# A change to a kernel

A Trainium2 kernel in raw Bass. Each change is traced through the code before it is run; then its result is given, and at the end why.

## The inputs

From the reference program:

~~~python
kernel_name = 'mk_vit_tower_d1_tok_img768_r4_28b017'
~~~

The reference program's inputs, by name, type and shape:

~~~text
x: float32 [64, 3, 224, 224]
L0_tok_W: float32 [192, 768]
L0_tok_b: float32 [192]
L0_tok_class_token: float32 [1, 192]
L0_tok_pos_embed: float32 [197, 192]
L0_attn_w_q: float32 [8, 192, 96]
L0_attn_w_k: float32 [8, 192, 96]
L0_attn_w_v: float32 [8, 192, 96]
L0_attn_w_o: float32 [8, 96, 192]
L0_attn_rel_emb: float32 [8, 199, 96, 1]
L0_ffn_qkv_w: float32 [192, 2304]
L0_ffn_qkv_b: float32 [2304]
L0_ffn_q_norm_w: float32 [64]
L0_ffn_q_norm_b: float32 [64]
L0_ffn_k_norm_w: float32 [64]
L0_ffn_k_norm_b: float32 [64]
L0_ffn_wg_w: float32 [192, 10]
L0_ffn_wg0_w: float32 [192, 2]
L0_ffn_wg1_w: float32 [192, 2]
L0_ffn_proj_w: float32 [768, 192]
L0_ffn_proj_b: float32 [192]
~~~

## The kernel

This version passes the check below. Parts that the changes do not touch are left out, as marked.

~~~python
from contextlib import ExitStack
import concourse.bass as bass
from concourse import mybir
ALU = mybir.AluOpType
ACT = mybir.ActivationFunctionType
AX = mybir.AxisListType
F32 = mybir.dt.float32
F32R = mybir.dt.float32r
IMAGES, CHANNELS, SIDE = 64, 3, 224
GRID = 14
PATCH = SIDE // GRID
DIM = 192
PATCHES = GRID * GRID
SEQ = PATCHES + 1
AH, AD = 8, 96
FH, FD = 12, 64
SHARED = 2
ROUTED = FH - SHARED
TOPK = 2
MAX_DIST = 100
LN_EPS = 1e-5
FLT_EPS = 1.1920929e-07
TILES = 2
HALF = PATCHES // TILES
ROWS = HALF + 1
COLS = TILES * ROWS
KEYS = (ROWS, HALF)
TILE_AT = (slice(0, ROWS), slice(ROWS, COLS))
PW = PATCH // 2
TOK_K = CHANNELS * PATCH
QK_W = 2 * FH * FD
V_W = FH * FD
GATES_W = 2 + SHARED + ROUTED
W1_W = 3 * AH * AD
W2_W = QK_W + V_W + GATES_W
CHUNK = 512
VCHUNK = 384
HEADS = AH + FH
AG, FG = AH // 2, FH // 2
LAG = 3
FILL = {
# ... lines 42 to 44 left out
    15: [("v1", 0, 0)], 16: [("v1", 0, 1)], 17: [("v1", 1, 0)], 18: [("v1", 1, 1)], 19: [("qk2", 0, 0)],
}
EARLY = [("qk2", 0, 0)]
PREP = {s: ("qk1", s + 1) for s in range(AH - 1)}
PREP |= {AH - 1 + 2 * j: ("ft", j) for j in range(FG)}
PREP |= {10: ("x1t",), 16: ("x2t",), HEADS - 1: ("qk1", 0)}
BANK_ORDER = [u for s in range(HEADS) for u in FILL.get(s, []) + ([PREP[s]] if s in PREP else [])]
assert len(BANK_ORDER) % 2 == 0
BANK_USES = len(BANK_ORDER) // 2
BANK_USE = {name: n for n, name in enumerate(BANK_ORDER)}
V2_ORDER = [name[1:] for name in BANK_ORDER if name[0] == "v2"]
DVE_STEPS = 50
class Turn:
    def __init__(self, k, parity, half, att, ffn, tok, proj, before):
        self.k, self.p, self.half = k, parity, half
        self.att, self.ffn, self.tok, self.proj = att, ffn, tok, proj
        self.before = before
    def has(self, name):
        if name[0] in ("tok", "x1t", "v1") or name == ("qk1", 0):
            return self.tok
        if name[0] in ("qk1", "out", "x2t") or name in EARLY:
            return self.att
        return self.proj if name[0] == "proj" else self.ffn
    def head(self, g):
        if g < 0:
            return self.before.head(g + HEADS) if self.before else None
        return self.att if g < AH else self.ffn
def turns_before():
    t = Turn(-1, 1, 0, False, False, True, False, None)
    yield t
    t = Turn(0, 0, 0, True, False, True, False, t)
    yield t
    yield Turn(1, 1, 0, True, True, True, False, t)
def loop_turn(it, p):
    full = Turn(None, None, None, True, True, True, True, None)
    return Turn(it * 2 + (2 + p), p, it + 1, True, True, True, True, full)
LOOPS = (IMAGES - 4) // 2
def turns_after():
    t = Turn(None, None, None, True, True, True, True, None)
    for k in range(2 + 2 * LOOPS, IMAGES + 2):
        t = Turn(k, k % 2, k // 2, k < IMAGES, k <= IMAGES, k < IMAGES - 1, True, t)
        yield t
LAST_STEP = 12
def steps_of(t):
    last = isinstance(t.k, int) and t.k == IMAGES + 1
    return range(LAST_STEP + 1 if last else HEADS)
class Steps:
    def __init__(self, sem, base=0):
        self.sem, self.base, self.n = sem, base, 0
    def mark(self, ins):
        ins.then_inc(self.sem, 1)
        self.n += 1
    def value(self):
        return self.base + self.n
def vit_kernel(nc, x, tok_w, tok_b, cls, pos, w_q, w_k, w_v, w_o, rel_emb, qkv_w, qkv_b,
               qn_w, qn_b, kn_w, kn_b, wg, wg0, wg1, proj_w, proj_b, out):
    ext_w = 2 * (SEQ - 1) + 1
    dist_dram = nc.dram_tensor("dist_ext", (AH, SEQ, ext_w), F32, kind="Internal").ap()
    with ExitStack() as ctx:
        def sb(name, shape, dt=F32):
            return ctx.enter_context(nc.sbuf_tensor(name, shape, dt))
        def ps(name, shape):
            return ctx.enter_context(nc.psum_tensor(name, shape, F32))
        def sem(name):
            return ctx.enter_context(nc.semaphore(name))
        ident = sb("ident", [128, 128])
# ... lines 111 to 121 left out
        aff = sb("aff", [128, 4])
        ximg = sb("ximg", [2 * TOK_K, GRID, SIDE])
        h0 = [sb(f"h0_{p}", [ROWS, TILES, DIM]) for p in range(2)]
        h1 = sb("h1", [ROWS, TILES, DIM])
        h1b = [sb(f"h1b{p}", [ROWS, TILES, DIM]) for p in range(2)]
        osb = [sb(f"osb{p}", [ROWS, TILES, DIM]) for p in range(2)]
        xn = [sb(f"xn{n}", [ROWS, TILES, DIM + 64]) for n in (1, 2)]
        xh = [sb(f"xh{n}", [128, 2, COLS], F32R) for n in (1, 2)]
        xl = [sb(f"xl{n}", [128, COLS], F32R) for n in (1, 2)]
        values = sb("values", [128, 2, TILES * V_W])
        v1, v2 = (values[0:ROWS, n, :].rearrange("p (t e) -> p t e", t=TILES) for n in range(2))
        qkt = [sb(f"qkt{i}", [AD, 2, COLS]) for i in range(2)]
        logits = [sb(f"logits{i}", [ROWS, TILES, COLS]) for i in range(2)]
        prob = [sb(f"prob{i}", [ROWS, TILES, COLS]) for i in range(4)]
        negmax = [sb(f"negmax{i}", [ROWS, 2 * TILES]) for i in range(4)]
        psumr = [sb(f"rowsum{i}", [ROWS, TILES]) for i in range(4)]
# ... lines 138 to 143 left out
        sq_full = sb("sq", [128, QK_W])
        sq = sq_full[0:ROWS, :]
        ss = sb("ss", [ROWS, TILES, 2 * FH])
        qz = [[sb(f"qz{i}{a}", [128, COLS]) for a in range(2)] for i in range(2)]
        kt = [sb(f"kt{i}", [128, COLS]) for i in range(2)]
        bn = [sb(f"bn{n}", [ROWS, TILES, 6]) for n in (1, 2)]
        mv = [sb(f"mv{n}", [ROWS, TILES, 2]) for n in (1, 2)]
        var = [sb(f"var{n}", [ROWS, TILES]) for n in (1, 2)]
# ... lines 152 to 170 left out
        bank_s = [ps(f"bank_s{i}", [128, 512]) for i in range(2)]
# ... lines 172 to 195 left out
        s_var, s_rstd, s_xn, s_xhi, s_xlo = (
            [sem(f"s_{what}{n}") for n in (1, 2)] for what in ("var", "rstd", "xn", "xhi", "xlo"))
# ... lines 198 to 200 left out
        s_score = sem("s_score")
        s_logit = sem("s_logit")
        s_max = sem("s_max")
        s_exp = sem("s_exp")
        s_rec = sem("s_rec")
        s_prob = sem("s_prob")
        s_pt = sem("s_pt")
# ... lines 208 to 218 left out
        s_glog = sem("s_glog")
        s_gexp = sem("s_gexp")
        s_ft = sem("s_ft")
        s_fk = sem("s_fk")
        s_osb = sem("s_osb")
        s_out = [sem(f"s_out{p}") for p in range(2)]
        def ev(img, per_image, n):
            return img * per_image + n + 1
        def head_ev(t, g):
            return (t.k + 1) * HEADS + (g + 2)
        def pair_ev(t, u):
            return (t.k + 1) * (HEADS // 2) + (u + 2)
        def pass_over(eng, sem_, value):
            eng.wait_ge(sem_, value - 1)
            eng.sem_inc(sem_, 1)
        def q_bank(name):
            return bank_q[BANK_USE[name] % 2]
        def q_full(eng, t, name):
            n = BANK_USE[name]
            eng.wait_ge(s_q_full[n % 2], (t.k + 1) * BANK_USES + (n // 2 + 1))
        def q_wait_free(eng, t, name):
            n = BANK_USE[name]
            value = (t.k + 1) * BANK_USES + n // 2
            if not isinstance(value, int) or value > 0:
                eng.wait_ge(s_q_free[n % 2], value)
        def q_filled(ins, name):
            ins.then_inc(s_q_full[BANK_USE[name] % 2], 1)
        def q_free(eng, name, done, value):
            eng.wait_ge(done, value)
            eng.sem_inc(s_q_free[BANK_USE[name] % 2], 1)
        block = ctx.enter_context(nc.Block())
        x_rows = x.rearrange("n c (i r) w -> n c r i w", r=PATCH)
        N_MISC = 4 + 2 + 2 + 1 + 8 + 2 + AH + FG
        N_ZEROED = 3 + 7 + 4
        @block.sync
        def _(sp):
            def load_w1(dst_rows, src_rows):
                n = src_rows.stop - src_rows.start
                for k, w in enumerate((w_q, w_k, w_v)):
                    for dst, at in dst_rows:
                        o = dst[at:at + n, k * AH * AD:(k + 1) * AH * AD].rearrange("e (h d) -> e h d", h=AH)
                        sp.dma_start(o, w[:, src_rows, :].rearrange("h e d -> e h d")).then_inc(s_stage1, 16)
# ... lines 261 to 303 left out
            def load_x(img):
                for g in range(2):
                    for c in range(CHANNELS):
                        part = slice(g * TOK_K + c * PATCH, g * TOK_K + (c + 1) * PATCH)
                        w = SIDE - g * PW
                        src = x_rows[img, c, :, :, g * PW:SIDE] if isinstance(img, int) else \
                            x_rows[bass.ds(img, 1), c, :, :, g * PW:SIDE].rearrange("n r i w -> (n r) i w")
                        sp.dma_start(ximg[part, :, 0:w], src).then_inc(s_x, 16)
# ... lines 312 to 315 left out
            def turn(t):
                if t.proj:
                    img = t.k - 2
                    sp.wait_ge(s_osb, ev(img, TILES, 1) + 1)
                    at = (lambda a, b: out[img, a:b, :]) if isinstance(img, int) else \
                        (lambda a, b: out[bass.ds(img, 1), a:b, :].rearrange("n s e -> (n s) e"))
                    o = osb[t.p]
                    sp.dma_start(at(1, ROWS), o[0:HALF, 0, :]).then_inc(s_out[t.p], 16)
                    sp.dma_start(at(0, 1), o[HALF:ROWS, 0, :]).then_inc(s_out[t.p], 16)
                    sp.dma_start(at(ROWS, SEQ), o[0:HALF, 1, :]).then_inc(s_out[t.p], 16)
                if t.tok and not (isinstance(t.k, int) and t.k + 2 >= IMAGES):
                    q_full(sp, t, ("tok", 1))
                    load_x(t.k + 2)
# ... lines 329 to 338 left out
        def _(pe):
# ... lines 340 to 350 left out
            r1 = 2 * MAX_DIST - 1 - 128
            nc.tensor.transpose(bank_s[0][0:AH, 0:128], rel_sum[:, 0, :], ident[:, :]).then_inc(s_rel_t, 1)
            nc.tensor.transpose(bank_s[1][0:AH, 0:r1], rel_sum[0:r1, 1, :], ident[0:r1, 0:r1]).then_inc(s_rel_t, 1)
            def embed(bank, r):
                for w in range(PW):
                    cols = ximg[:, r * 7:(r + 1) * 7, :].rearrange("k i (j w) -> k i j w", w=PATCH)[:, :, :, w]
                    ins = nc.tensor.matmul(bank[0:HALF, 0:DIM], cols, wtok[:, w, :],
                                           start=(w == 0), stop=(w == PW - 1))
                return ins
            def transpose_x(bank, n):
                for t in range(TILES):
                    nc.tensor.transpose(bank[:, t * ROWS:(t + 1) * ROWS], xn[n][:, t, 0:128], ident[0:ROWS, 0:ROWS])
                    ins = nc.tensor.transpose(bank[:, COLS + t * ROWS:COLS + (t + 1) * ROWS],
                                              xn[n][:, t, 128:256], ident[0:ROWS, 0:ROWS])
                return ins
            def terms(n, w):
                hi_a, lo_a, hi_c, lo_c = w
                return [(xh[n][:, 0, :], lo_a), (xl[n][:, :], hi_a), (xh[n][:, 1, :], lo_c),
                        (xh[n][:, 1, :], hi_c), (xh[n][:, 0, :], hi_a)]
            def rows_by(bank_out, n, w, t, cols):
                tt = terms(n, w)
                for i, (a, b) in enumerate(tt):
                    ins = nc.tensor.matmul(bank_out, a[:, TILE_AT[t]], b[:, cols], start=(i == 0), stop=(i == len(tt) - 1))
                return ins
# ... lines 375 to 435 left out
            def fill_or_pass(t, name):
                if t.has(name):
                    fill(t, name)
                else:
                    q_wait_free(pe, t, name)
                    pe.sem_inc(s_q_full[BANK_USE[name] % 2], 1)
                    pe.sem_inc(s_q_free[BANK_USE[name] % 2], 1)
            def score(t, g):
                if not t.head(g):
                    return pass_over(pe, s_score, head_ev(t, g))
                if AH > g - 2 >= 0 and t.att:
                    pe.wait_ge(s_logit, ev(t.k, AH, g - 2))
                else:
                    pe.wait_ge(s_exp, head_ev(t, g - 2))
                if g < AH:
                    pe.wait_ge(s_qkt, ev(t.k, AH, g))
                    q, k = qkt[g % 2][:, 0, :], qkt[g % 2][:, 1, :]
                else:
                    j = (g - AH) // 2
                    pe.wait_ge(s_fk, ev(t.k - 1, FG, j))
                    q, k = qz[j % 2][g % 2], kt[j % 2][:, :]
                for r in range(TILES):
                    ins = nc.tensor.matmul(bank_s[g % 2][0:ROWS, r * COLS:(r + 1) * COLS], q[:, TILE_AT[r]], k,
                                           start=True, stop=True)
                ins.then_inc(s_score, 1)
            def transpose_p(t, g):
                if t.head(g) is None:
                    return None
                if not t.head(g):
                    return pass_over(pe, s_pt, head_ev(t, g))
                pe.wait_ge(s_prob, head_ev(t, g))
                pe.wait_ge(s_pte[g % 2], pair_ev(t, g // 2 - 1))
                for kt_ in range(TILES):
                    for r in range(TILES):
                        ins = nc.tensor.transpose(
                            bank_t[g % 2][0:ROWS, kt_ * COLS + r * ROWS:kt_ * COLS + (r + 1) * ROWS],
                            prob[g % 4][:, r, TILE_AT[kt_]], ident[0:ROWS, 0:ROWS])
                ins.then_inc(s_pt, 1)
            def mix(t, g):
                if t.head(g) is None:
                    return None
                if not t.head(g):
                    return pass_over(pe, s_pv, head_ev(t, g))
                pe.wait_ge(s_pte[g % 2], pair_ev(t, g // 2))
                u = g // 2
                if g % 2 == 0:
                    pe.wait_ge(s_ctx, pair_ev(t, u - 2))
                bank = bank_c[u % 2]
                gg = g % HEADS
                if gg < AH:
                    o, v = bank[0:AD, (g % 2) * COLS:(g % 2 + 1) * COLS], v1
                    cols = slice(gg * AD, (gg + 1) * AD)
                    if gg == 0:
                        pe.wait_ge(s_v1, ev(t.k, 4, 3))
                else:
                    f = gg - AH
                    o, v = bank[(f % 2) * 64:(f % 2) * 64 + 64, 0:COLS], v2
                    cols = slice(f * FD, (f + 1) * FD)
                    if f == 0:
                        pe.wait_ge(s_v2, ev(t.k - 1, 4, 3))
                for kt_ in range(TILES):
                    n = KEYS[kt_]
                    ins = nc.tensor.matmul(o, v[0:n, kt_, cols], probt[g % 2][0:n, kt_, :],
                                           start=(kt_ == 0), stop=(kt_ == 1))
                ins.then_inc(s_pv, 1)
            def turn(t):
                for s in steps_of(t):
                    for name in FILL.get(s, []):
                        fill_or_pass(t, name)
                    transpose_p(t, s - LAG)
                    mix(t, s - LAG - 1)
                    if s in PREP:
                        fill_or_pass(t, PREP[s])
                    score(t, s)
            for s in (s_score, s_pt, s_pv):
                pe.sem_inc(s, 1)
# ... lines 512 to 521 left out
        def _(act):
            def split_weights(tiles, first, n):
                for i, st in enumerate((stage_a, stage_c)):
                    act.wait_ge(s_staged, first + i + 1)
                    nc.scalar.activation(tiles[2 * i][:, :], st[:, 0:n], ACT.Copy).then_inc(s_whi, 1)
# ... lines 527 to 540 left out
            def split_hi(t, name, n):
                q_full(act, t, name)
                nc.scalar.activation(xh[n][:, :, :].rearrange("p a n -> p (a n)"), q_bank(name)[:, 0:2 * COLS],
                                     ACT.Copy).then_inc(s_xhi[n], 1)
            def qk_copy(t, h):
                name = ("qk1", h)
                img = t.k + 1 if h == 0 else t.k
                q_full(act, t, name)
                act.wait_ge(s_score, head_ev(t, h - 2 if h >= 2 else AH - 1 if h == 0 else -1))
                nc.scalar.activation(qkt[h % 2][:, :, :].rearrange("p a n -> p (a n)"),
                                     q_bank(name)[0:AD, 0:2 * COLS], ACT.Copy).then_inc(s_qkt, 1)
                q_free(act, name, s_qkt, ev(img, AH, h))
            def turned(t, j):
                name = ("ft", j)
                q_full(act, t, name)
                act.wait_ge(s_score, head_ev(t, AH + 2 * (j - 2) + 1 if j >= 2 else -1))
                bank = q_bank(name)
                for a in range(2):
                    r = slice(64 * a, 64 * a + 64)
                    ins = nc.scalar.activation(qz[j % 2][a][r, :], bank[r, 0:COLS], ACT.Identity,
                                               bias=aff[r, 1:2], scale=aff[r, 0:1])
                ins.then_inc(s_ft, 1)
            def exps(t, g):
                if not t.head(g):
                    return pass_over(act, s_exp, head_ev(t, g))
                act.wait_ge(s_max, head_ev(t, g))
                act.wait_ge(s_pt, head_ev(t, g - 4))
                for r in range(TILES):
                    a = logits[g % 2][:, r, 0:SEQ] if g < AH else bank_s[g % 2][0:ROWS, r * COLS:r * COLS + SEQ]
                    ins = nc.scalar.activation(prob[g % 4][:, r, 0:SEQ], a, ACT.Exp,
                                               bias=negmax[g % 4][:, r:r + 1],
                                               accum_out=psumr[g % 4][:, r:r + 1])
                ins.then_inc(s_exp, 1)
            def pt_copy(t, g):
                if g % 2 or t.head(g) is None:
                    return None
                if not t.head(g):
                    return pass_over(act, s_pte[0], pair_ev(t, g // 2))
                act.wait_ge(s_pt, head_ev(t, g))
                act.wait_ge(s_pv, head_ev(t, g - 2))
                nc.scalar.activation(probt[0][:, :, :].rearrange("p a n -> p (a n)"),
                                     bank_t[0][0:ROWS, 0:2 * COLS], ACT.Copy).then_inc(s_pte[0], 1)
            def ctx_copy(t, u):
                if t.head(2 * u) is None:
                    return None
                if not t.head(2 * u):
                    return pass_over(act, s_ctx, pair_ev(t, u))
                act.wait_ge(s_pv, head_ev(t, 2 * u + 1))
                uu = u % (HEADS // 2)
                if uu < AG:
                    nc.scalar.activation(ctx1[:, 2 * uu:2 * uu + 2, :].rearrange("p a n -> p (a n)"),
                                         bank_c[u % 2][0:AD, 0:2 * COLS], ACT.Copy).then_inc(s_ctx, 1)
                else:
                    nc.scalar.activation(ctx2[:, uu - AG, :], bank_c[u % 2][:, 0:COLS],
                                         ACT.Copy).then_inc(s_ctx, 1)
            def squares(t, r):
                act.wait_ge(s_qk2, ev(t.k - 1, 6, r * 3 + 2))
                if r == 1:
                    act.wait_ge(s_ss, ev(t.k - 1, TILES, 0))
                nc.scalar.activation(sq[:, :], qk2[:, r, :], ACT.Square).then_inc(s_sq, 1)
            def turn(t):
                for s in steps_of(t):
                    if s % 2 == 0:
                        ctx_copy(t, (s - LAG - 3) // 2)
                    pt_copy(t, s - LAG)
                    if s in PREP and t.has(PREP[s]):
                        name = PREP[s]
                        if name[0] == "qk1":
                            qk_copy(t, name[1])
                        elif name[0] == "ft":
                            turned(t, name[1])
                        else:
                            split_hi(t, name, 0 if name[0] == "x1t" else 1)
                    exps(t, s)
                    if t.ffn and s in (1, 3):
                        squares(t, s // 2)
                    if t.ffn and s == 6:
                        act.wait_ge(s_glog, t.k)
                        nc.scalar.activation(gexp[:, :, 0:GATES_W], glog[:, :, 0:GATES_W],
                                             ACT.Exp).then_inc(s_gexp, 1)
# ... lines 621 to 630 left out
        def _(dve):
            chain = Steps(s_dve)
            def step(ins):
                chain.mark(ins)
                return ins
            def ready(apart=False):
                dve.wait_ge(s_dve, chain.value())
                if apart:
                    dve.sem_inc(s_apart, 1)
# ... lines 640 to 664 left out
            def split_weights(tiles, first, n):
                for i, st in enumerate((stage_a, stage_c)):
                    dve.wait_ge(s_whi, first + i + 1)
                    for half in range(2):
                        cols = slice(half * (n // 2), (half + 1) * (n // 2))
                        nc.vector.tensor_tensor(tiles[2 * i + 1][:, cols], st[:, cols],
                                                tiles[2 * i][:, cols].bitcast(F32), ALU.subtract).then_inc(s_wlo, 1)
# ... lines 672 to 692 left out
            def statistics(h, n):
                for r in range(TILES):
                    step(nc.vector.bn_stats(bn[n][:, r, :], h[:, r, :]))
                ready(apart=True)
                for r in range(TILES):
                    step(nc.vector.bn_aggr(mv[n][:, r, :], bn[n][:, r, :]))
                ready()
                nc.vector.tensor_scalar(var[n][:, :], mv[n][:, :, 1], LN_EPS, None, ALU.add).then_inc(s_var[n], 1)
            def normalise(h, n, img):
                dve.wait_ge(s_rstd[n], img + 1)
                for r in range(TILES):
                    step(nc.vector.tensor_scalar(xn[n][:, r, 0:DIM], h[:, r, :], mv[n][:, r, 0:1],
                                                 rstd[n][:, r:r + 1], ALU.subtract, ALU.mult))
                ready()
                nc.vector.tensor_copy(xn[n][:, :, DIM:], xn[n][:, :, 128:DIM]).then_inc(s_xn[n], 1)
            def split_lo(t, name, n, img):
                dve.wait_ge(s_xhi[n], img + 1)
                bank = q_bank(name)
                step(nc.vector.tensor_tensor(xl[n][:, :], bank[:, 0:COLS], xh[n][:, 0, :].bitcast(F32), ALU.subtract))
                nc.vector.tensor_tensor(xh[n][64:128, 1, :], bank[64:128, COLS:2 * COLS],
                                        xh[n][64:128, 1, :].bitcast(F32), ALU.subtract).then_inc(s_xlo[n], 1)
                q_free(dve, name, s_xlo[n], img + 1)
            def by_tile(bank, rows, n):
                return bank[0:rows, 0:TILES * n].rearrange("p (t e) -> p t e", t=TILES)
            two = lambda a: a[:, :, 0:4].rearrange("p t (s n) -> p t s n", s=2)
# ... lines 718 to 737 left out
            def v_copy(t, name):
                _, r, c = name
                q_full(dve, t, name)
                if (r, c) == (0, 0):
                    dve.wait_ge(s_pv, head_ev(t, AH - 1))
                nc.vector.tensor_copy(v1[:, r, c * VCHUNK:(c + 1) * VCHUNK],
                                      q_bank(name)[0:ROWS, 0:VCHUNK]).then_inc(s_v1, 1)
                q_free(dve, name, s_v1, ev(t.k + 1, 4, r * 2 + c))
            def turned_keys(t, j):
                name = ("ft", j)
                dve.wait_ge(s_ft, ev(t.k - 1, FG, j))
                dve.wait_ge(s_score, head_ev(t, AH + 2 * (j - 2) + 1 if j >= 2 else -1))
                nc.vector.tensor_scalar(kt[j % 2][:, :], q_bank(name)[:, COLS:2 * COLS], aff[:, 2:3], aff[:, 3:4],
                                        ALU.mult, ALU.add).then_inc(s_fk, 1)
                q_free(dve, name, s_fk, ev(t.k - 1, FG, j))
            def variance(t, r):
                dve.wait_ge(s_sq, ev(t.k - 1, TILES, r))
                nc.vector.reduce_sum(ss[:, r, :], sq[:, :].rearrange("p (h d) -> p h d", d=FD),
                                     AX.X).then_inc(s_ss, 1)
                dve.wait_ge(s_ss, ev(t.k - 1, TILES, r))
                nc.vector.tensor_scalar(ss[:, r, :], ss[:, r, :], 1.0 / FD, LN_EPS, ALU.mult,
                                        ALU.add).then_inc(s_qvar, 1)
            def normalise_qk(t, r):
                dve.wait_ge(s_qrstd, ev(t.k - 1, TILES, r))
                view = qk2[:, r, :].rearrange("p (h d) -> p h d", d=FD)
                nc.vector.tensor_tensor(view, view, ss[:, r, :].unsqueeze(2).to_broadcast([ROWS, 2 * FH, FD]),
                                        ALU.mult).then_inc(s_qn, 1)
            def gate_logits(t):
                lg = glog
                step(nc.vector.tensor_reduce(gmax[:, :, 0:2], two(lg), AX.X, ALU.max))
                step(nc.vector.tensor_reduce(gmax[:, :, 2:3], lg[:, :, 4:14], AX.X, ALU.max))
                ready()
                step(nc.vector.tensor_tensor(two(lg), two(lg), b2(gmax), ALU.subtract))
                ready()
                nc.vector.tensor_tensor(lg[:, :, 4:14], lg[:, :, 4:14], b10(gmax[:, :, 2:3]),
                                        ALU.subtract).then_inc(s_glog, 1)
# ... lines 774 to 813 left out
            def maxes(t, g):
                if not t.head(g):
                    return pass_over(dve, s_max, head_ev(t, g))
                dve.wait_ge(s_score, head_ev(t, g))
                bank = bank_s[g % 2]
                nm = negmax[g % 4]
                if g < AH:
                    dve.wait_ge(s_exp, head_ev(t, g - 2))
                    dve.sem_inc(s_apart, 1)
                    for r in range(TILES):
                        ins = nc.vector.tensor_tensor_reduce(
                            logits[g % 2][:, r, 0:SEQ], bank[0:ROWS, r * COLS:r * COLS + SEQ],
                            dist[:, r, g, 0:SEQ], 1.0, -3.0e38, ALU.add, ALU.max, nm[:, 2 + r:3 + r])
                    ins.then_inc(s_logit, 1)
                    dve.wait_ge(s_logit, ev(t.k, AH, g))
                    nc.vector.tensor_scalar(nm[:, 0:TILES], nm[:, 2:4], -1.0, None, ALU.mult).then_inc(s_max, 1)
                else:
                    dve.wait_ge(s_exp, head_ev(t, g - 4))
                    nc.vector.tensor_reduce(nm[:, 0:TILES], bank[0:ROWS, 0:2 * COLS]
                                            .rearrange("p (t k) -> p t k", t=TILES)[:, :, 0:SEQ],
                                            AX.X, ALU.max, negate=True).then_inc(s_max, 1)
            def recip(t, g):
                if t.head(g) is None:
                    return None
                if not t.head(g):
                    return pass_over(dve, s_rec, head_ev(t, g))
                dve.wait_ge(s_exp, head_ev(t, g))
                dve.wait_ge(s_prob, head_ev(t, g - 4))
                if g % HEADS < AH:
                    nc.vector.reciprocal(rec[g % 4][:, :], psumr[g % 4][:, :]).then_inc(s_rec, 1)
                else:
                    step(nc.vector.reciprocal(psumr[g % 4][:, :], psumr[g % 4][:, :]))
                    ready()
                    nc.vector.tensor_tensor(rec[g % 4][:, :], psumr[g % 4][:, :], gate[:, :, g % HEADS - AH],
                                            ALU.mult).then_inc(s_rec, 1)
            def pt_copy(t, g):
                if g % 2 == 0 or t.head(g) is None:
                    return None
                if not t.head(g):
                    return pass_over(dve, s_pte[1], pair_ev(t, g // 2))
                dve.wait_ge(s_pt, head_ev(t, g))
                dve.wait_ge(s_pv, head_ev(t, g - 2))
                nc.vector.tensor_copy(probt[1][:, :, :].rearrange("p a n -> p (a n)"),
                                      bank_t[1][0:ROWS, 0:2 * COLS]).then_inc(s_pte[1], 1)
            def new_h(t, r):
                q_full(dve, t, ("tok", r))
                step(nc.vector.tensor_tensor(h0[1 - t.p][0:HALF, r, :], q_bank(("tok", r))[0:HALF, 0:DIM],
                                             posb[0:HALF, r, :], ALU.add))
                q_free(dve, ("tok", r), s_dve, chain.value())
                if r == 1:
                    statistics(h0[1 - t.p], 0)
            def attended(t, r):
                q_full(dve, t, ("out", r))
                if r == 0 and not (isinstance(t.k, int) and t.k == 0):
                    dve.wait_ge(s_h1b, t.k)
                nc.vector.tensor_tensor(h1[:, r, :], q_bank(("out", r))[0:ROWS, 0:DIM], h0[t.p][:, r, :],
                                        ALU.add).then_inc(s_h1, 1)
                q_free(dve, ("out", r), s_h1, ev(t.k, TILES, r))
                if r == 1:
                    statistics(h1, 1)
            def output(t, r):
                q_full(dve, t, ("proj", r))
                if r == 0:
                    dve.wait_ge(s_out[t.p], (t.half - 1) * 48 + 16)
                    dve.wait_ge(s_h1b, t.k - 1)
                nc.vector.tensor_tensor(osb[t.p][:, r, :], q_bank(("proj", r))[0:ROWS, 0:DIM], h1b[t.p][:, r, :],
                                        ALU.add).then_inc(s_osb, 1)
                q_free(dve, ("proj", r), s_osb, ev(t.k - 2, TILES, r) + 1)
            def turn(t):
                for s in steps_of(t):
                    for name in FILL.get(s, []):
                        if name[0] in ("qk2", "v2") and t.has(name):
                            add_bias(t, name)
                        if name[0] == "proj" and t.proj:
                            output(t, name[1])
                        if name[0] == "tok" and t.tok:
                            new_h(t, name[1])
                        if name[0] == "out" and t.att:
                            attended(t, name[1])
                        if name[0] == "v1" and t.tok:
                            v_copy(t, name)
                    if s == 9 and t.tok:
                        normalise(h0[1 - t.p], 0, t.k + 1)
                    if s == 15 and t.att:
                        normalise(h1, 1, t.k)
                    pt_copy(t, s - LAG)
                    recip(t, s - 1)
                    if s in PREP and t.has(PREP[s]):
                        name = PREP[s]
                        if name[0] == "x1t":
                            split_lo(t, name, 0, t.k + 1)
                        if name[0] == "x2t":
                            split_lo(t, name, 1, t.k)
                    maxes(t, s)
                    if t.ffn:
                        if s in PREP and PREP[s][0] == "ft":
                            turned_keys(t, PREP[s][1])
                        if s in (2, 4):
                            variance(t, s // 2 - 1)
                        if s in (5, 6):
                            normalise_qk(t, s - 5)
                        if s == 5:
                            gate_logits(t)
                        if s == 7:
                            gates_select(t)
                        if s == 8:
                            gates_scale(t)
# ... lines 921 to 934 left out
        def _(pool):
            nc.gpsimd.memset(ident[:, :], 0.0).then_inc(s_ident, 1)
            nc.gpsimd.memset(eps_pow[:, :], -0.5).then_inc(s_ident, 1)
            pool.wait_ge(s_ident, 2)
            nc.gpsimd.affine_select(out=ident[:, :], in_=ident[:, :], compare_op=ALU.not_equal, fill=1.0,
                                    base=0, pattern=[[-1, 128]], channel_multiplier=1).then_inc(s_ident, 1)
            zeros = [posb[96:ROWS, 1, :], h0[0][96:ROWS, 1, :], dist[:, 1, :, :]]
            zeros += [qz[i][a][64 * (1 - a):64 * (2 - a), :] for i in range(2) for a in range(2)]
            zeros += [pr[:, :, SEQ:COLS] for pr in prob]
            for n, z in enumerate(zeros):
                pool.wait_ge(s_ident, 3 + n)
                nc.gpsimd.memset(z, 0.0).then_inc(s_ident, 1)
            pool.wait_ge(s_ident, N_ZEROED)
            def rsqrt(ready, value, done, a, b, n):
                pool.wait_ge(ready, value)
                nc.gpsimd.tensor_tensor(b, a, eps_pow[0:ROWS, 0:n], ALU.pow).then_inc(done, 1)
            def scale(t, g):
                if t.head(g) is None:
                    return None
                if not t.head(g):
                    return pass_over(pool, s_prob, head_ev(t, g))
                pool.wait_ge(s_rec, head_ev(t, g))
                pr = prob[g % 4][:, :, 0:SEQ]
                nc.gpsimd.tensor_tensor(pr, pr, rec[g % 4][:, :].unsqueeze(2).to_broadcast([ROWS, TILES, SEQ]),
                                        ALU.mult).then_inc(s_prob, 1)
            def turn(t):
                for s in steps_of(t):
                    if s == 8 and t.tok:
                        rsqrt(s_var[0], t.k + 2, s_rstd[0], var[0][:, :], rstd[0][:, :], TILES)
                    if s == 14 and t.att:
                        rsqrt(s_var[1], t.k + 1, s_rstd[1], var[1][:, :], rstd[1][:, :], TILES)
                    scale(t, s - 1)
                    if s in (2, 4) and t.ffn:
                        r = s // 2 - 1
                        rsqrt(s_qvar, ev(t.k - 1, TILES, r), s_qrstd, ss[:, r, :], ss[:, r, :], 2 * FH)
                    if s == 18 and t.att:
                        pool.wait_ge(s_h1, ev(t.k, TILES, 1))
                        if t.proj:
                            pool.wait_ge(s_osb, ev(t.k - 2, TILES, 1) + 1)
                        nc.gpsimd.tensor_tensor(h1b[t.p][:, :, :], h1[:, :, :],
                                                bproj[:, :].unsqueeze(1).to_broadcast([ROWS, TILES, DIM]),
                                                ALU.add).then_inc(s_h1b, 1)
            pool.sem_inc(s_prob, 1)
            for t in turns_before():
# ... lines 979 to 984 left out
_INS = ["x", "L0_tok_W", "L0_tok_b", "L0_tok_class_token", "L0_tok_pos_embed", "L0_attn_w_q", "L0_attn_w_k",
# ... lines 986 to 988 left out
_OUTS = [((IMAGES, SEQ, DIM), "float32")]
def kernel(**inputs):
# ... lines 991 to 996 left out
    for name in _INS:
        a = _np.ascontiguousarray(inputs[name])
        arrays[f"in_{name}_dram"] = a
        args.append(nc.dram_tensor(f"in_{name}_dram", a.shape, _mybir.dt.from_np(a.dtype), kind="ExternalInput").ap())
    for i, (shape, dtype) in enumerate(_OUTS):
        dt = _mybir.dt.from_np(_np.dtype(dtype))
        args.append(nc.dram_tensor(f"out_{i}_dram", shape, dt, kind="ExternalOutput").ap())
# ... lines 1004 to 1008 left out
~~~

## The check

Each version is built for the chip and then run in the instruction-level simulator with its race detector on. The run must end, and the outputs must be finite and agree with the reference within bounds. A version can fail by a data race, a semaphore race, a deadlock, NaN or inf, wrong values, a read of memory that it has not written, or a refusal by the build. The simulator fills memory that was never written with NaN and refuses most reads of bytes that still belong to an earlier tile.

## Change 1, to the kernel above

~~~diff
--- before.py
+++ after.py
@@ -45,15 +45,16 @@
     15: [("v1", 0, 0)], 16: [("v1", 0, 1)], 17: [("v1", 1, 0)], 18: [("v1", 1, 1)], 19: [("qk2", 0, 0)],
 }
 EARLY = [("qk2", 0, 0)]
-PREP = {s: ("qk1", s + 1) for s in range(AH - 1)}
-PREP |= {AH - 1 + 2 * j: ("ft", j) for j in range(FG)}
-PREP |= {10: ("x1t",), 16: ("x2t",), HEADS - 1: ("qk1", 0)}
-BANK_ORDER = [u for s in range(HEADS) for u in FILL.get(s, []) + ([PREP[s]] if s in PREP else [])]
+PREP = {s: [("qk1", s + 1)] for s in range(AH - 1)}
+PREP |= {7: [("ft", 0)], 11: [("x1t",)], 17: [("x2t",)], HEADS - 1: [("qk1", 0)]}
+PREP |= {AH - 2 + 2 * j: [("ft", j)] for j in range(1, FG)}
+BANK_ORDER = [u for s in range(HEADS) for u in FILL.get(s, []) + PREP.get(s, [])]
 assert len(BANK_ORDER) % 2 == 0
 BANK_USES = len(BANK_ORDER) // 2
 BANK_USE = {name: n for n, name in enumerate(BANK_ORDER)}
 V2_ORDER = [name[1:] for name in BANK_ORDER if name[0] == "v2"]
-DVE_STEPS = 50
+STACK_STEPS = {7: [0, 1]} | {AH - 2 + f: [f] for f in range(2, FH)}
+DVE_STEPS = 74
 class Turn:
     def __init__(self, k, parity, half, att, ffn, tok, proj, before):
         self.k, self.p, self.half = k, parity, half
@@ -124,14 +125,12 @@
         h0 = [sb(f"h0_{p}", [ROWS, TILES, DIM]) for p in range(2)]
         h1 = sb("h1", [ROWS, TILES, DIM])
         h1b = [sb(f"h1b{p}", [ROWS, TILES, DIM]) for p in range(2)]
-        osb = [sb(f"osb{p}", [ROWS, TILES, DIM]) for p in range(2)]
-        xn = [sb(f"xn{n}", [ROWS, TILES, DIM + 64]) for n in (1, 2)]
+        xn = sb("xn", [ROWS, TILES, DIM + 64])
         xh = [sb(f"xh{n}", [128, 2, COLS], F32R) for n in (1, 2)]
         xl = [sb(f"xl{n}", [128, COLS], F32R) for n in (1, 2)]
         values = sb("values", [128, 2, TILES * V_W])
         v1, v2 = (values[0:ROWS, n, :].rearrange("p (t e) -> p t e", t=TILES) for n in range(2))
         qkt = [sb(f"qkt{i}", [AD, 2, COLS]) for i in range(2)]
-        logits = [sb(f"logits{i}", [ROWS, TILES, COLS]) for i in range(2)]
         prob = [sb(f"prob{i}", [ROWS, TILES, COLS]) for i in range(4)]
         negmax = [sb(f"negmax{i}", [ROWS, 2 * TILES]) for i in range(4)]
         psumr = [sb(f"rowsum{i}", [ROWS, TILES]) for i in range(4)]
@@ -144,8 +143,8 @@
         sq_full = sb("sq", [128, QK_W])
         sq = sq_full[0:ROWS, :]
         ss = sb("ss", [ROWS, TILES, 2 * FH])
-        qz = [[sb(f"qz{i}{a}", [128, COLS]) for a in range(2)] for i in range(2)]
-        kt = [sb(f"kt{i}", [128, COLS]) for i in range(2)]
+        turned_qk = sb("turned_qk", [128, 2, COLS])
+        stack = [[sb(f"stack{i}{a}", [128, 3, COLS], F32R) for a in range(2)] for i in range(2)]
         bn = [sb(f"bn{n}", [ROWS, TILES, 6]) for n in (1, 2)]
         mv = [sb(f"mv{n}", [ROWS, TILES, 2]) for n in (1, 2)]
         var = [sb(f"var{n}", [ROWS, TILES]) for n in (1, 2)]
@@ -219,7 +218,8 @@
         s_glog = sem("s_glog")
         s_gexp = sem("s_gexp")
         s_ft = sem("s_ft")
-        s_fk = sem("s_fk")
+        s_stack = sem("s_stack")
+        s_dup = sem("s_dup")
         s_osb = sem("s_osb")
         s_out = [sem(f"s_out{p}") for p in range(2)]
         def ev(img, per_image, n):
@@ -319,7 +319,7 @@
                     sp.wait_ge(s_osb, ev(img, TILES, 1) + 1)
                     at = (lambda a, b: out[img, a:b, :]) if isinstance(img, int) else \
                         (lambda a, b: out[bass.ds(img, 1), a:b, :].rearrange("n s e -> (n s) e"))
-                    o = osb[t.p]
+                    o = h1b[t.p]
                     sp.dma_start(at(1, ROWS), o[0:HALF, 0, :]).then_inc(s_out[t.p], 16)
                     sp.dma_start(at(0, 1), o[HALF:ROWS, 0, :]).then_inc(s_out[t.p], 16)
                     sp.dma_start(at(ROWS, SEQ), o[0:HALF, 1, :]).then_inc(s_out[t.p], 16)
@@ -359,9 +359,9 @@
                 return ins
             def transpose_x(bank, n):
                 for t in range(TILES):
-                    nc.tensor.transpose(bank[:, t * ROWS:(t + 1) * ROWS], xn[n][:, t, 0:128], ident[0:ROWS, 0:ROWS])
+                    nc.tensor.transpose(bank[:, t * ROWS:(t + 1) * ROWS], xn[:, t, 0:128], ident[0:ROWS, 0:ROWS])
                     ins = nc.tensor.transpose(bank[:, COLS + t * ROWS:COLS + (t + 1) * ROWS],
-                                              xn[n][:, t, 128:256], ident[0:ROWS, 0:ROWS])
+                                              xn[:, t, 128:256], ident[0:ROWS, 0:ROWS])
                 return ins
             def terms(n, w):
                 hi_a, lo_a, hi_c, lo_c = w
@@ -452,11 +452,16 @@
                     q, k = qkt[g % 2][:, 0, :], qkt[g % 2][:, 1, :]
                 else:
                     j = (g - AH) // 2
-                    pe.wait_ge(s_fk, ev(t.k - 1, FG, j))
-                    q, k = qz[j % 2][g % 2], kt[j % 2][:, :]
+                    pe.wait_ge(s_stack, ev(t.k - 1, FH, g - AH))
+                    pe.wait_ge(s_dup, ev(t.k - 1, FH, g - AH))
+                    st = stack[j % 2][g % 2]
                 for r in range(TILES):
-                    ins = nc.tensor.matmul(bank_s[g % 2][0:ROWS, r * COLS:(r + 1) * COLS], q[:, TILE_AT[r]], k,
-                                           start=True, stop=True)
+                    o = bank_s[g % 2][0:ROWS, r * COLS:(r + 1) * COLS]
+                    if g < AH:
+                        ins = nc.tensor.matmul(o, q[:, TILE_AT[r]], k, start=True, stop=True)
+                    else:
+                        nc.tensor.matmul(o, st[:, 0, TILE_AT[r]], st[:, 1, :], start=True, stop=False)
+                        ins = nc.tensor.matmul(o, st[:, 0, TILE_AT[r]], st[:, 2, :], start=False, stop=True)
                 ins.then_inc(s_score, 1)
             def transpose_p(t, g):
                 if t.head(g) is None:
@@ -504,8 +509,8 @@
                         fill_or_pass(t, name)
                     transpose_p(t, s - LAG)
                     mix(t, s - LAG - 1)
-                    if s in PREP:
-                        fill_or_pass(t, PREP[s])
+                    for name in PREP.get(s, []):
+                        fill_or_pass(t, name)
                     score(t, s)
             for s in (s_score, s_pt, s_pv):
                 pe.sem_inc(s, 1)
@@ -553,20 +558,31 @@
             def turned(t, j):
                 name = ("ft", j)
                 q_full(act, t, name)
+                if j > 0:
+                    act.wait_ge(s_stack, ev(t.k - 1, FH, 2 * j - 1))
+                    act.wait_ge(s_dup, ev(t.k - 1, FH, 2 * j - 1))
+                else:
+                    act.wait_ge(s_score, head_ev(t, -1))
+                bank = q_bank(name)
+                for n in range(2):
+                    nc.scalar.activation(turned_qk[:, n, :], bank[:, n * COLS:(n + 1) * COLS], ACT.Identity,
+                                         bias=aff[:, 2 * n + 1:2 * n + 2],
+                                         scale=aff[:, 2 * n:2 * n + 1]).then_inc(s_ft, 1)
+                q_free(act, name, s_ft, ev(t.k - 1, FH, 2 * j + 1))
+            def double_keys(t, f):
+                j, a = f // 2, f % 2
+                own, other = slice(64 * a, 64 * a + 64), slice(64 * (1 - a), 64 * (2 - a))
+                act.wait_ge(s_ft, ev(t.k - 1, FH, 2 * j + 1))
                 act.wait_ge(s_score, head_ev(t, AH + 2 * (j - 2) + 1 if j >= 2 else -1))
-                bank = q_bank(name)
-                for a in range(2):
-                    r = slice(64 * a, 64 * a + 64)
-                    ins = nc.scalar.activation(qz[j % 2][a][r, :], bank[r, 0:COLS], ACT.Identity,
-                                               bias=aff[r, 1:2], scale=aff[r, 0:1])
-                ins.then_inc(s_ft, 1)
+                nc.scalar.activation(stack[j % 2][a][other, 1, :], turned_qk[own, 1, :], ACT.Copy).then_inc(s_dup, 1)
             def exps(t, g):
                 if not t.head(g):
                     return pass_over(act, s_exp, head_ev(t, g))
                 act.wait_ge(s_max, head_ev(t, g))
-                act.wait_ge(s_pt, head_ev(t, g - 4))
+                if g >= AH:
+                    act.wait_ge(s_pt, head_ev(t, g - 4))
                 for r in range(TILES):
-                    a = logits[g % 2][:, r, 0:SEQ] if g < AH else bank_s[g % 2][0:ROWS, r * COLS:r * COLS + SEQ]
+                    a = prob[g % 4][:, r, 0:SEQ] if g < AH else bank_s[g % 2][0:ROWS, r * COLS:r * COLS + SEQ]
                     ins = nc.scalar.activation(prob[g % 4][:, r, 0:SEQ], a, ACT.Exp,
                                                bias=negmax[g % 4][:, r:r + 1],
                                                accum_out=psumr[g % 4][:, r:r + 1])
@@ -603,8 +619,9 @@
                     if s % 2 == 0:
                         ctx_copy(t, (s - LAG - 3) // 2)
                     pt_copy(t, s - LAG)
-                    if s in PREP and t.has(PREP[s]):
-                        name = PREP[s]
+                    for name in PREP.get(s, []):
+                        if not t.has(name):
+                            continue
                         if name[0] == "qk1":
                             qk_copy(t, name[1])
                         elif name[0] == "ft":
@@ -612,6 +629,9 @@
                         else:
                             split_hi(t, name, 0 if name[0] == "x1t" else 1)
                     exps(t, s)
+                    for f in STACK_STEPS.get(s, []):
+                        if t.ffn:
+                            double_keys(t, f)
                     if t.ffn and s in (1, 3):
                         squares(t, s // 2)
                     if t.ffn and s == 6:
@@ -701,10 +721,10 @@
             def normalise(h, n, img):
                 dve.wait_ge(s_rstd[n], img + 1)
                 for r in range(TILES):
-                    step(nc.vector.tensor_scalar(xn[n][:, r, 0:DIM], h[:, r, :], mv[n][:, r, 0:1],
+                    step(nc.vector.tensor_scalar(xn[:, r, 0:DIM], h[:, r, :], mv[n][:, r, 0:1],
                                                  rstd[n][:, r:r + 1], ALU.subtract, ALU.mult))
                 ready()
-                nc.vector.tensor_copy(xn[n][:, :, DIM:], xn[n][:, :, 128:DIM]).then_inc(s_xn[n], 1)
+                nc.vector.tensor_copy(xn[:, :, DIM:], xn[:, :, 128:DIM]).then_inc(s_xn[n], 1)
             def split_lo(t, name, n, img):
                 dve.wait_ge(s_xhi[n], img + 1)
                 bank = q_bank(name)
@@ -743,13 +763,18 @@
                 nc.vector.tensor_copy(v1[:, r, c * VCHUNK:(c + 1) * VCHUNK],
                                       q_bank(name)[0:ROWS, 0:VCHUNK]).then_inc(s_v1, 1)
                 q_free(dve, name, s_v1, ev(t.k + 1, 4, r * 2 + c))
-            def turned_keys(t, j):
-                name = ("ft", j)
-                dve.wait_ge(s_ft, ev(t.k - 1, FG, j))
+            def stacks(t, f):
+                j, a = f // 2, f % 2
+                own, other = slice(64 * a, 64 * a + 64), slice(64 * (1 - a), 64 * (2 - a))
+                st = stack[j % 2][a]
+                dve.wait_ge(s_ft, ev(t.k - 1, FH, 2 * j + 1))
                 dve.wait_ge(s_score, head_ev(t, AH + 2 * (j - 2) + 1 if j >= 2 else -1))
-                nc.vector.tensor_scalar(kt[j % 2][:, :], q_bank(name)[:, COLS:2 * COLS], aff[:, 2:3], aff[:, 3:4],
-                                        ALU.mult, ALU.add).then_inc(s_fk, 1)
-                q_free(dve, name, s_fk, ev(t.k - 1, FG, j))
+                step(nc.vector.tensor_copy(st[own, 0:2, :], turned_qk[own, :, :]))
+                ready()
+                step(nc.vector.tensor_tensor(st[other, 0, :], turned_qk[own, 0, :], st[own, 0, :].bitcast(F32),
+                                             ALU.subtract))
+                nc.vector.tensor_tensor(st[own, 2, :], turned_qk[own, 1, :], st[own, 1, :].bitcast(F32),
+                                        ALU.subtract).then_inc(s_stack, 1)
             def variance(t, r):
                 dve.wait_ge(s_sq, ev(t.k - 1, TILES, r))
                 nc.vector.reduce_sum(ss[:, r, :], sq[:, :].rearrange("p (h d) -> p h d", d=FD),
@@ -818,11 +843,11 @@
                 bank = bank_s[g % 2]
                 nm = negmax[g % 4]
                 if g < AH:
-                    dve.wait_ge(s_exp, head_ev(t, g - 2))
+                    dve.wait_ge(s_pt, head_ev(t, g - 4))
                     dve.sem_inc(s_apart, 1)
                     for r in range(TILES):
                         ins = nc.vector.tensor_tensor_reduce(
-                            logits[g % 2][:, r, 0:SEQ], bank[0:ROWS, r * COLS:r * COLS + SEQ],
+                            prob[g % 4][:, r, 0:SEQ], bank[0:ROWS, r * COLS:r * COLS + SEQ],
                             dist[:, r, g, 0:SEQ], 1.0, -3.0e38, ALU.add, ALU.max, nm[:, 2 + r:3 + r])
                     ins.then_inc(s_logit, 1)
                     dve.wait_ge(s_logit, ev(t.k, AH, g))
@@ -874,9 +899,8 @@
             def output(t, r):
                 q_full(dve, t, ("proj", r))
                 if r == 0:
-                    dve.wait_ge(s_out[t.p], (t.half - 1) * 48 + 16)
                     dve.wait_ge(s_h1b, t.k - 1)
-                nc.vector.tensor_tensor(osb[t.p][:, r, :], q_bank(("proj", r))[0:ROWS, 0:DIM], h1b[t.p][:, r, :],
+                nc.vector.tensor_tensor(h1b[t.p][:, r, :], q_bank(("proj", r))[0:ROWS, 0:DIM], h1b[t.p][:, r, :],
                                         ALU.add).then_inc(s_osb, 1)
                 q_free(dve, ("proj", r), s_osb, ev(t.k - 2, TILES, r) + 1)
             def turn(t):
@@ -892,22 +916,21 @@
                             attended(t, name[1])
                         if name[0] == "v1" and t.tok:
                             v_copy(t, name)
-                    if s == 9 and t.tok:
+                    if s == 10 and t.tok:
                         normalise(h0[1 - t.p], 0, t.k + 1)
-                    if s == 15 and t.att:
+                    if s == 16 and t.att:
                         normalise(h1, 1, t.k)
                     pt_copy(t, s - LAG)
                     recip(t, s - 1)
-                    if s in PREP and t.has(PREP[s]):
-                        name = PREP[s]
-                        if name[0] == "x1t":
+                    for name in PREP.get(s, []):
+                        if name[0] == "x1t" and t.tok:
                             split_lo(t, name, 0, t.k + 1)
-                        if name[0] == "x2t":
+                        if name[0] == "x2t" and t.att:
                             split_lo(t, name, 1, t.k)
                     maxes(t, s)
                     if t.ffn:
-                        if s in PREP and PREP[s][0] == "ft":
-                            turned_keys(t, PREP[s][1])
+                        for f in STACK_STEPS.get(s, []):
+                            stacks(t, f)
                         if s in (2, 4):
                             variance(t, s // 2 - 1)
                         if s in (5, 6):
@@ -939,7 +962,7 @@
             nc.gpsimd.affine_select(out=ident[:, :], in_=ident[:, :], compare_op=ALU.not_equal, fill=1.0,
                                     base=0, pattern=[[-1, 128]], channel_multiplier=1).then_inc(s_ident, 1)
             zeros = [posb[96:ROWS, 1, :], h0[0][96:ROWS, 1, :], dist[:, 1, :, :]]
-            zeros += [qz[i][a][64 * (1 - a):64 * (2 - a), :] for i in range(2) for a in range(2)]
+            zeros += [stack[i][a][64 * (1 - a):64 * (2 - a), 2, :].bitcast(F32) for i in range(2) for a in range(2)]
             zeros += [pr[:, :, SEQ:COLS] for pr in prob]
             for n, z in enumerate(zeros):
                 pool.wait_ge(s_ident, 3 + n)
@@ -970,7 +993,7 @@
                     if s == 18 and t.att:
                         pool.wait_ge(s_h1, ev(t.k, TILES, 1))
                         if t.proj:
-                            pool.wait_ge(s_osb, ev(t.k - 2, TILES, 1) + 1)
+                            pool.wait_ge(s_out[t.p], (t.half - 1) * 48 + 64)
                         nc.gpsimd.tensor_tensor(h1b[t.p][:, :, :], h1[:, :, :],
                                                 bproj[:, :].unsqueeze(1).to_broadcast([ROWS, TILES, DIM]),
                                                 ALU.add).then_inc(s_h1b, 1)
~~~

### Trace

1. The diff, hunk by hunk.
- `PREP` becomes lists: `ft` at steps 7, 8, 10, 12, 14, 16; `x1t` at 11, `x2t` at 17. New `STACK_STEPS`; `DVE_STEPS` 50 to 74.
- Buffers: `osb`, `logits`, `qz`, `kt` removed; `xn` single; new `turned_qk` (F32, [128, 2, 198]) and `stack[i][a]` (F32R, [128, 3, 198]).
- `s_fk` replaced by `s_stack`, `s_dup`.
- SP stores from `h1b[t.p]`.
- `transpose_x` reads the shared `xn`.
- `score`: FFN heads run two F32R matmuls on `stack`; PE loop over `PREP`.
- ACT: `turned` writes `turned_qk` and frees the bank; new `double_keys`; `exps` in place on `prob` for g < 8.
- DVE: `normalise` on shared `xn`, moved to steps 10 and 16; `stacks` replaces `turned_keys`; `maxes` writes `prob`, waits `s_pt`; `output` in place on `h1b`.
- POOL: zero list covers `stack[..][other, 2, :]` as F32; `h1b` write waits `s_out`.

2. Counts. `stacks` calls `step` twice, 12 times a turn: 50 + 24 = 74, equal to `DVE_STEPS`. `PREP` keys are 0..6, 7, 8, 10, 11, 12, 14, 16, 17, 19: 16 names with no key collision, the same 16 as before, so the parity assert holds. The zero list is still 3 + 4 + 4 = 11 entries, ending at `s_ident` 14 = `N_ZEROED`. `s_ft` now rises twice per j, 12 a turn, matching `ev(t.k - 1, FH, 2 * j + 1)`; for k = 1, j = 0 that is 2.

3. Are the DVE operands in `stacks` legal? The Trainium skill, VectorE page, says the back end refuses a `tensor_tensor` whose SBUF inputs start at different partitions. `tensor_tensor(st[other, 0, :], turned_qk[own, 0, :], st[own, 0, :].bitcast(F32), ...)` has both inputs at `own` (0 or 64); only the output moves to `other`. The third instruction has everything at `own`. The input rule is met in both.

4. Who writes each part of `stack`, and as which dtype? For a = 0 (own 0:64, other 64:128):
- [own, 0] and [own, 1]: DVE copy, F32R view.
- [other, 0]: DVE subtract, F32R view.
- [other, 1]: ACT Copy in `double_keys`, F32R view.
- [own, 2]: DVE subtract, F32R view.
- [other, 2]: POOL `memset(z, 0.0)` through `.bitcast(F32)`.

All six parts are written before `score`, and the product is qhi·khi + qlo·khi + qhi·klo + qlo·0, a sound split. The sixth part differs in kind: the matmul `st[:, 0, ...], st[:, 2, :]` reads all 128 partitions as F32R, and half of them were produced by an instruction whose output dtype is F32. Every printed writer of `xh` and `xl` writes through the F32R view and uses `.bitcast(F32)` only on reads. The Trainium skill, DMA page, treats a float32r destination as a cast from float32, so the two are distinct on the write side. Whether the build accepts an F32-typed producer of an F32R matmul operand, the Trainium skill does not say. This stays open as a possible refusal.

5. Is the reuse of `turned_qk` and `stack` ordered? `turned` for j = 1, k = 1 waits `s_stack >= 2` and `s_dup >= 2`, the last readers of pair 0. For j = 0 it waits `s_score >= head_ev(t, -1)`; score of head 19 of the previous turn itself waited `s_stack` and `s_dup` for f = 11. `stacks` and `double_keys` for j = 2 wait the score of head 9, the last reader of `stack[0]`. The final subtract in `stacks` reads `st[own, 1, :]` after `ready()`. These waits close it.

6. Can the new waits cycle? `STACK_STEPS` puts f = 0, 1 at step 7, f = 2 at 8, f = 3 at 9, f = 11 at 17. ACT step 8 `turned(1)` needs DVE step 7 `stacks(1)` and its own step 7 `double_keys(1)`. ACT step 10 `turned(2)` needs f = 3 from step 9. DVE step 8 `stacks(2)` needs `s_ft` from ACT step 8, which does not depend on DVE step 8. Step 10 `stacks(4)` needs score 9, from PE step 9. `score(19)` needs f = 11 from step 17. Each wait points to an earlier point, so no cycle appears in the printed lines.

7. The removed wait `dve.wait_ge(s_exp, head_ev(t, g - 2))` in `maxes`. The new write into `prob[g % 4]` waits `s_pt` of head g − 4, whose transpose waited `s_prob`, after `s_rec`, after `s_exp` of g − 4. That also orders `negmax[g % 4]` and `psumr[g % 4]`. `exps` for g < 8 inherits the order through `s_max`. The `bank_s` read stays behind `s_score`, and `score(g + 2)` still waits `s_logit`. In step order, `maxes(g)` needs `transpose_p(g − 4)` from PE step g − 1, which is earlier.

8. The shared `xn`. `normalise(h1, 1)` at DVE step 16 follows `split_lo(x1t)` at step 11, which waited `s_xhi[0]`, incremented after ACT's `q_full` on the `x1t` transposes. The next turn's step 10 write follows `split_lo(x2t)` at step 17 likewise. In turn −1 there is no `x2t` and no second write. Both directions run through `s_xhi`.

9. `h1b` in place. The old wait `(t.half - 1) * 48 + 16` meant all earlier stores of that parity done, with a base of 16. The new value adds 48, this turn's three stores: k = 2, half 1 gives 64; k = 63, half 31 gives 1504. It is a full count, and the next stores on that semaphore come two turns later, after `s_osb`, which follows `s_h1b`. `output` with r = 0 at k + 2 waits `s_h1b >= k + 1`, the POOL write of turn k. POOL step 18 needs SP's stores, which need only `s_osb` from earlier DVE steps. The write after the DMA read is ordered.

10. Moved preparation. `x1t` at 11 feeds `v1` at 15 onward, and `x2t` at 17 feeds `("qk2", 0, 0)` at 19. `ft 1` at step 8 follows `normalise_qk` at 5 and 6. The bank parities shift with the order. The waits inside `fill`, `add_bias` and `FILL` lines 42 to 44 are left out, so these orders are not confirmed.

11. Space per partition. Removed: `osb` 3072, one `xn` 2048, `logits` 3168, `qz` 3168, `kt` 1584, in all 13040 bytes. Added: `turned_qk` 1584, `stack` 4 × 2376 = 9504, in all 11088. The total falls by 1952 bytes.

12. Weighing. Counts, reuse waits and step order close on printed lines (steps 2, 5 to 9). The main open item is step 4: the POOL memset writes `stack[..][other, 2, :]` as F32 and the second score matmul reads it as F32R. A build objection there would come before any run and on every schedule. A race through the unprinted `fill` waits is only possible. The forecast is a refusal by the build, with a pass as the next most likely result.

Verdict before the run: the build refuses it (chance of passing: 40 in 100).

### Result

The version passed the check.

## Why change 1 passed

A near version failed with a data race:

~~~text
RaceCondition: Single-core race (core 0)
WRITE(turned_qk) without proper synchronization with prior op READ(turned_qk) which is Activation instruction #105, but this WRITE is only synchronized with Activation instructions through #102.
Prior Instruction I-5115 : ACT Activation wait:S[s_score]>=41 out=[dt.float32r@stack00_set+38214:[[594, 64], [1, 198]]] in=[dt.float32@turned_qk_set+198:[[396, 64], [1, 198]], 0, 1, 0] func=ActivationFunctionType.Copy  update:S[s_dup]++1
[cut]
~~~

From that version to this one:

~~~diff
--- before.py
+++ after.py
@@ -561,4 +561,5 @@
                 if j > 0:
                     act.wait_ge(s_stack, ev(t.k - 1, FH, 2 * j - 1))
+                    act.wait_ge(s_dup, ev(t.k - 1, FH, 2 * j - 1))
                 else:
                     act.wait_ge(s_score, head_ev(t, -1))
~~~

The weakest place is the single `turned_qk` buffer, which ScalarE both writes (`turned`) and reads (`double_keys`).

The near version's message names the reader I-5115. Its offset 38214 = 64 × 594 + 198 is partitions 64 onward, slot 1 of `stack00`, and `s_score>=41` is `head_ev(t, -1)` for k = 1. That is `double_keys` for f = 0 at step 7.

The writer is cut from the message and is likely `turned` for j = 1 at step 8. There, besides `q_full`, the near version waited only on `s_stack`, which carries ScalarE's progress up to the `s_ft` increments. This fits the message's numbers: #102 as the second write of `turned(0)`, the two `exps` activations next, then the copy as #105.

The added line `act.wait_ge(s_dup, ev(t.k - 1, FH, 2 * j - 1))` waits for 2, meaning both copies of pair 0 have completed. For j = 0 the `s_score` wait covers it, because `score` waits on `s_dup`.

The rule comes from the message: issue order on ScalarE does not order a write after an earlier read; a wait or an explicit drain must. The Trainium skill's PSUM page calls ScalarE's queue strict FIFO, which concerns issue; whether this write can overtake the read on a chip was not run. The passing kernel had no such buffer: `turned` wrote `qz` straight from PSUM.

The trace in hindsight. Steps 4 and 12 went wrong. Step 4 admitted that "the Trainium skill does not say" whether an F32-typed producer of an F32R operand is accepted. Step 12 still forecast "a refusal by the build". It assumed a dtype check on producers that no printed line states. The DMA rule that step 4 cited covers casts during a DMA, and this write is a POOL memset.

The write in question is `nc.gpsimd.memset(z, 0.0)`, which writes only zeros, through a `.bitcast(F32)` view of the same 4-byte width. The passing version keeps that memset and was built.

Step 5 had already closed the real risk with "`s_dup >= 2`", but step 12 did not rank it as the riskiest access. The numbers in steps 2, 6, 9 and 11 hold on recount (74, 16 names, 14, 64, 1504, 1952). The "base of 16" in step 9 is inferred from the old wait, since its source is left out.

To carry over. When a change adds a staging buffer that one engine both reads and rewrites, check that the rewrite is ordered after each earlier reader, the same engine's included: here by waits on `s_stack` and `s_dup`, or on `s_score`, whose increment comes after waits on both. Here a zero memset through an F32 view of an F32R matmul operand was built, so for such a memset a refusal that no printed line states should not outrank checks that closed.
